# A change to a kernel

A Trainium2 kernel in Tile for eight cores. Each change is traced through the code before it is run; then its result is given, and at the end why.

## The inputs

From the reference program:

~~~python
kernel_name = 'mk_recurrent_d1_jaxref_r4_f62941'
~~~

The reference program's inputs, by name, type and shape, before any split over the cores:

~~~text
L0_attn_x: bfloat16 [2, 2048, 512]
L0_attn_conv_w: bfloat16 [512, 1, 4]
L0_attn_conv_b: bfloat16 [512]
L0_attn_xproj_w: bfloat16 [160, 512]
L0_attn_dtproj_w: bfloat16 [512, 128]
L0_attn_dtproj_b: bfloat16 [512]
L0_attn_A_log: bfloat16 [512, 16]
L0_attn_D_param: bfloat16 [512]
L0_ffn_wg: bfloat16 [512, 8]
L0_ffn_fc1_w: bfloat16 [8, 512, 2048]
L0_ffn_fc1_b: bfloat16 [8, 2048]
L0_ffn_fc2_w: bfloat16 [8, 2048, 512]
L0_ffn_fc2_b: bfloat16 [8, 512]
~~~

## The kernel

This version passes the check below. Parts that the changes do not touch are left out, as marked.

~~~python
from contextlib import ExitStack
import numpy as np
import concourse.bass as bass
import concourse.tile as tile
from concourse import mybir
from concourse.libnrt import (
    PhysicalAddress,
    get_dma_mask_from_physical,
    logical_to_physical_core_id,
)
F32 = mybir.dt.float32
BF16 = mybir.dt.bfloat16
I32 = mybir.dt.int32
U32 = mybir.dt.uint32
AF = mybir.ActivationFunctionType
OP = mybir.AluOpType
AX = mybir.AxisListType
POOL = mybir.EngineType.Pool
NR = 8
S = 4096
D = 512
NS = 16
E = 8
CAP = 1024
HID = 2048
TOK = 512
T = 2048
EPS = 1e-5
TCH = 1024
NCH = T // TCH
N_ARMS = 256
# ... lines 32 to 44 left out
def _bits(mask):
    return [e for e in range(16) if mask >> e & 1]
def _spread(src, dsts):
    routes = {d: get_dma_mask_from_physical(src, d) for d in dsts}
    per = 16 // len(dsts)
# ... lines 50 to 60 left out
class Arm:
    def __init__(self, arm):
        self.me = arm.logical % NR
        base = arm.logical - self.me
        self.phys = [
            logical_to_physical_core_id(base + r, arm.node_id_4 & 1, trn_type="TRN2")
            for r in range(NR)
        ]
    def spread(self, ranks):
        m = _spread(self.phys[self.me], [self.phys[r] for r in ranks])
        return {r: m[self.phys[r]] for r in ranks}
    def xfer(self, src, dst, rank, mask, sem):
        pa = PhysicalAddress.from_phys(self.phys[rank])
        return bass.RemoteDMATransfer(
            dma_engine_mask=mask,
            srcs=[src],
            dsts=[bass.Dst(dst, rid=pa.rid, pnc=pa.pnc, write_sem=sem.sem)],
            alu_op=bass.HOSTGEN_ALU_COPY,
        )
def kernel(tc, ins, outs):
    nc = tc.nc
    x = ins["L0_attn_x"]
    out = outs[0]
    xf = x[:, :, :].rearrange("b t d -> (b t) d")
    of = out[:, :, :].rearrange("b t d -> (b t) d")
    bcd = nc.dram_tensor("bcd", [32, T], BF16)
    eod = nc.dram_tensor("eod", [E * CAP, D], BF16)
    fin_d = [nc.dram_tensor(f"fin_d{j}", [NR, 128 * D], BF16) for j in range(4)]
    cnp = np.zeros((128, 385), np.float32)
    cnp[:, 0:128] = np.eye(128)
    cnp[:, 128:256] = np.tril(np.ones((128, 128)), -1)
    cnp[:, 256:384] = np.arange(128)[None, :]
    cnp[:, 384] = np.arange(128)
    c_all = nc.inline_tensor(cnp, name="c_all")
    pid_s = nc.sync.partition_id()
    pid_v = nc.vector.partition_id()
    with ExitStack() as es:
        cst = es.enter_context(tc.tile_pool(name="cst", bufs=1))
        wk = es.enter_context(tc.tile_pool(name="wk", bufs=2))
        ps = es.enter_context(tc.tile_pool(name="ps", bufs=2, space=bass.MemoryType.PSUM))
        info_all = cst.tile([128, 8, 16], F32, name="info_all")
        u2 = cst.tile([128, 4, TOK], BF16, name="u2")
        xna = cst.tile([128, 4, TOK], BF16, name="xna")
        dta = cst.tile([128, T], BF16, name="dta")
        yx = cst.tile([128, 4, 4, 128], BF16, name="yx")
        cc = es.enter_context(
            tc.collective(
                replica_groups=[list(range(8))],
                shared_outs=[info_all[:], u2[:], xna[:], dta[:], yx[:], bcd[:, :], eod[:, :]] + [f[:, :] for f in fin_d],
                sems=11,
            )
        )
        s_info, s_dt, s_u, s_eo, s_y, s_bc, s_x = cc.sems[:7]
        s_fin = cc.sems[7:]
        es.enter_context(tc.manual_schedule())
        nc.scalar.preload_act_table_set("natural_log_exp_and_others")
        ones512 = cst.tile([128, 512], BF16, name="ones512")
        nc.vector.memset(ones512[:], 1.0)
        ones = ones512[:, 0:128]
        def keep_warm(n):
            pw = ps.tile([128, 512], F32, name="pw", tag="y", bufs=1)
            for _ in range(n):
                nc.tensor.matmul(pw[:], ones, ones512[:], start=True, stop=True)
        keep_warm(7)
        xt = cst.tile([128, 4, D], BF16, name="xt")
        for j in range(4):
            nc.sync.dma_start(out=xt[:, j, :], in_=xf[bass.ds(pid_s * TOK + j * 128, 128), :])
        call = cst.tile([128, 385], F32, name="call")
        nc.scalar.dma_start(out=call[:], in_=c_all[:, :])
        rampf = call[:, 256:384]
        wgt = cst.tile([128, 4, E], BF16, name="wgt")
        nc.scalar.dma_start(out=wgt[:], in_=ins["L0_ffn_wg"][:, :].rearrange("(k p) e -> p k e", p=128))
        cw = cst.tile([128, 16], BF16, name="cw")
# ... lines 134 to 137 left out
        xh = cst.tile([3, D], BF16, name="xh")
        nc.sync.dma_start(out=xh[:], in_=xf[bass.ds((pid_s * TOK + (S - 3)) % S, 3), :])
        xpw = cst.tile([128, 2, D], BF16, name="xpw", tag="c1")
        nc.scalar.dma_start(out=xpw[:, 0, :], in_=ins["L0_attn_xproj_w"][0:128, :])
        nc.scalar.dma_start(out=xpw[0:32, 1, :], in_=ins["L0_attn_xproj_w"][128:160, :])
        small = cst.tile([128, 6], BF16, name="small")
        nc.sync.dma_start(out=small[:, 0:4], in_=ins["L0_attn_conv_b"][:].rearrange("(k p) -> p k", p=128))
        dtw = cst.tile([128, 128], BF16, name="dtw")
        nc.sync.dma_start(out=dtw[:], in_=ins["L0_attn_dtproj_w"][:, :])
        b1r = cst.tile([16, 128], BF16, name="b1r")
        nc.sync.dma_start(out=b1r[:], in_=ins["L0_ffn_fc1_b"][0, :].rearrange("(m p) -> m p", p=128))
        nc.sync.dma_start(out=small[:, 4:5], in_=ins["L0_attn_dtproj_b"][:].rearrange("(k p) -> p k", p=128))
        alog = cst.tile([128, NS], BF16, name="alog")
        nc.sync.dma_start(out=alog[:], in_=ins["L0_attn_A_log"][:, :])
        b2r = cst.tile([1, D], BF16, name="b2r")
        nc.sync.dma_start(out=b2r[:], in_=ins["L0_ffn_fc2_b"][:, :])
        nc.sync.dma_start(out=small[:, 5:6], in_=ins["L0_attn_D_param"][:].rearrange("(k p) -> p k", p=128))
        w1 = cst.tile([128, 4, HID], BF16, name="w1")
        w2 = cst.tile([128, 16, D], BF16, name="w2")
        bigA = cst.tile([128, 4, 2048], BF16, name="bigA", tag="h1")
        seg = cst.tile([128, 8, 64], BF16, name="seg")
        nc.gpsimd.memset(seg[:], 1.0)
        nc.gpsimd.memset(seg[:, :, 0:1], 0.0)
        epst = cst.tile([128, 1], F32, name="epst")
        nc.vector.memset(epst[:], EPS)
        ident = cst.tile([128, 128], BF16, name="ident")
        nc.vector.tensor_copy(ident[:], call[:, 0:128])
        tri = cst.tile([128, 128], BF16, name="tri")
        nc.vector.tensor_copy(tri[:], call[:, 128:256])
        pidf = cst.tile([128, 1], F32, name="pidf")
        nc.vector.tensor_copy(pidf[:], call[:, bass.ds(pid_v + 256, 1)])
        hmask = cst.tile([128, 1], F32, name="hmask")
# ... lines 170 to 172 left out
        cwf = cst.tile([128, 16], F32, name="cwf")
# ... lines 174 to 177 left out
        NCOL = 32
        ohlo = cst.tile([128, 128, NCOL], BF16, name="ohlo", tag="g1")
        nc.gpsimd.tensor_copy(ohlo[:], rampf.unsqueeze(2).to_broadcast([128, 128, NCOL]))
        xT = bigA[:, 0, :].rearrange("p (k t) -> p k t", k=4)
        mv = cst.tile([128, 5, 2], F32, name="mv")
        for j in range(4):
            st = wk.tile([128, 6], F32, name="st", tag="st")
            nc.vector.bn_stats(st[:], xt[:, j, :])
            nc.vector.bn_aggr(mv[:, j, :], st[:])
            pt = ps.tile([128, 4, 128], BF16, name="pt", tag="tp")
# ... lines 188 to 190 left out
        st = wk.tile([128, 6], F32, name="st", tag="st")
# ... lines 192 to 194 left out
        lv = cst.tile([128, 5], F32, name="lv")
        rst = cst.tile([128, 5], F32, name="rst")
        nmt = cst.tile([128, 5], F32, name="nmt")
# ... lines 198 to 200 left out
        pr = ps.tile([128, 512], F32, name="pr", tag="fo", bufs=1)
# ... lines 202 to 208 left out
        xpT = cst.tile([128, 4, 160], BF16, name="xpT")
        pts = []
        for h in range(2):
            pt = ps.tile([128, 2, 160], BF16, name="pt", tag="fc", bufs=3)
# ... lines 213 to 217 left out
        ptw = ps.tile([128, 144], BF16, name="ptw", tag="fc", bufs=3)
# ... lines 219 to 221 left out
        dtwT = cst.tile([128, 128], BF16, name="dtwT")
        b1 = cst.tile([128, 16], F32, name="b1")
        xn = bigA[:, 1, :].rearrange("p (k t) -> p k t", k=4)
        def normalize(eng, j):
            if eng is nc.scalar:
                eng.activation(xn[:, j, :], xt[:, j, :], AF.Identity, bias=nmt[:, j : j + 1], scale=rst[:, j : j + 1])
            else:
                eng.tensor_scalar(xn[:, j, :], xt[:, j, :], rst[:, j : j + 1], nmt[:, j : j + 1], OP.mult, OP.add)
        normalize(nc.scalar, 0)
        normalize(nc.scalar, 1)
        csb = cst.tile([128, 8], F32, name="csb")
        nc.vector.tensor_copy(csb[:], pr[:, 32:40])
        lg = cst.tile([128, 4, 8], F32, name="lg")
        lt = cst.tile([128, 4, 8], F32, name="lt")
# ... lines 236 to 241 left out
        info = cst.tile([128, 4, 4], F32, name="info")
# ... lines 243 to 245 left out
        mx = cst.tile([128, 4, 8], F32, name="mx")
        ix = cst.tile([128, 4, 8], U32, name="ix")
# ... lines 248 to 254 left out
        )
        cc.wait_inc(s_info, inc, acquire=[info_all[:]])
        normalize(nc.vector, 2)
        normalize(nc.vector, 3)
# ... lines 259 to 261 left out
        ex = cst.tile([128, 4, 8], F32, name="ex")
        nc.vector.tensor_tensor(ex[:], mx[:], mx[:, :, 0:1].to_broadcast([128, 4, 8]), OP.subtract)
        rsh = cst.tile([128, 2], F32, name="rsh")
        nc.vector.tensor_scalar(rsh[:, 0:1], rst[:, 4:5], hmask[:], None, OP.mult)
        nc.vector.tensor_scalar(rsh[:, 1:2], nmt[:, 4:5], hmask[:], None, OP.mult)
        xhn = cst.tile([3, D], BF16, name="xhn")
        nc.vector.tensor_scalar(xhn[:], xh[:], rsh[0:3, 0:1], rsh[0:3, 1:2], OP.mult, OP.add)
        smf = cst.tile([128, 6], F32, name="smf")
        nc.vector.tensor_copy(smf[:], small[:])
        ddiag = cst.tile([128, 128], BF16, name="ddiag")
# ... lines 272 to 274 left out
        rampb = cst.tile([128, 128], BF16, name="rampb")
# ... lines 276 to 279 left out
        zz = cst.tile([128, 4], F32, name="zz")
        nc.vector.tensor_reduce(zz[:], ex[:], AX.X, OP.add)
        nc.vector.reciprocal(zz[:], zz[:])
        gp = cst.tile([128, 4, 2], F32, name="gp")
        nc.vector.tensor_tensor(gp[:], ex[:, :, 0:2], zz[:].unsqueeze(2).to_broadcast([128, 4, 2]), OP.mult)
        gs = cst.tile([128, 4], F32, name="gs")
        nc.vector.tensor_tensor(gs[:], gp[:, :, 0], gp[:, :, 1], OP.add)
        nc.vector.tensor_scalar(gs[:], gs[:], 1e-9, None, OP.max)
        nc.vector.reciprocal(gs[:], gs[:])
        nc.vector.tensor_tensor(gp[:], gp[:], gs[:].unsqueeze(2).to_broadcast([128, 4, 2]), OP.mult)
        nc.scalar.copy(dtwT[:], ptw[:, 0:128])
        nc.scalar.copy(b1[:], ptw[:, 128:144])
        xnT = cst.tile([128, 4, 4 + TOK], BF16, name="xnT", tag="a2")
        for j in range(4):
            pt = ps.tile([128, 4, 128], BF16, name="pt", tag="tp")
            for k in range(4):
                nc.tensor.transpose(pt[:, k, :], xn[:, j, k * 128 : (k + 1) * 128], ident[:])
            nc.scalar.copy(xnT[:, :, 4 + j * 128 : 4 + (j + 1) * 128], pt[:])
        pth = ps.tile([128, 4, 4], BF16, name="pth", tag="tp")
        for k in range(4):
            nc.tensor.transpose(pth[:, k, 0:3], xhn[0:3, k * 128 : (k + 1) * 128], ident[0:3, 0:3])
        nc.scalar.copy(xnT[:, :, 1:4], pth[:, :, 0:3])
        nc.scalar.preload_act_table_set("silu_and_others")
        usend = bigA[:, 3, :].rearrange("p (k t) -> p k t", k=4)
        ia = info_all[:].rearrange("p r (j v) -> p (r j) v", v=4)
        oho = cst.tile([128, 2, NCOL], BF16, name="oho")
        nc.vector.tensor_scalar(oho[:], ia[:, :, 0:2].rearrange("p c s -> p s c"), pidf[:], None, OP.is_equal)
        ohof = oho[:].rearrange("p s c -> p (s c)")
        pp = ps.tile([128, 512], F32, name="pp", tag="fo", bufs=1)
        pdt = ps.tile([128, 512], F32, name="pdt", tag="tp")
        pbc = ps.tile([128, 512], F32, name="pbc", tag="tp")
        def proj(k):
            nc.tensor.matmul(pdt[:], xpT[:, k, 0:128], usend[:, k, :], start=(k == 0), stop=(k == 3))
            nc.tensor.matmul(pbc[0:32, :], xpT[:, k, 128:160], usend[:, k, :], start=(k == 0), stop=(k == 3))
        nc.tensor.matmul(pp[:, 0:64], ones, ohof, start=True, stop=True)
        nc.tensor.matmul(pp[:, 64:128], tri[:], ohof, start=True, stop=True)
        for k in range(4):
            pc = ps.tile([128, 512], F32, name="pc", tag="fc", bufs=3)
            for j in range(4):
                nc.tensor.matmul(pc[:], cdiag[:, k * 4 + j, :], xnT[:, k, 1 + j : 1 + j + TOK], start=(j == 0), stop=(j == 3))
            nc.scalar.activation(usend[:, k, :], pc[:], AF.Silu, bias=smf[:, k : k + 1], scale=1.0)
            if k > 0:
                proj(k - 1)
        proj(3)
        dts = cst.tile([128, TOK], BF16, name="dts")
        nc.scalar.copy(dts[:], pdt[:])
        bcs = cst.tile([32, TOK], BF16, name="bcs")
        nc.scalar.copy(bcs[:], pbc[0:32, :])
        nc.scalar.preload_act_table_set("softplus")
        for raw in tc.SwitchCoreId([POOL], n=N_ARMS):
            arm = Arm(raw)
            b, q = arm.me // 4, arm.me % 4
            grp = [4 * b + i for i in range(4)]
            m = arm.spread(grp)
            cc.remote_dma_fused([arm.xfer(dts[:], dta[:, q * TOK : (q + 1) * TOK], g, m[g], s_dt) for g in grp])
            cc.remote_dma_fused([arm.xfer(bcs[:], bcd[:, q * TOK : (q + 1) * TOK], g, m[g], s_bc) for g in grp])
        cc.wait_inc(s_dt, 16, acquire=[dta[:]])
        cc.wait_inc(s_bc, 16, acquire=[bcd[:, :]])
        delta = cst.tile([128, T], F32, name="delta")
        du = cst.tile([128, T], BF16, name="du")
        vals = cst.tile([128, 5, NCOL], BF16, name="vals")
# ... lines 341 to 344 left out
        iso = cst.tile([128, 64], F32, name="iso")
        nc.vector.tensor_tensor_scan(iso[:], seg[:, 0, :], pp[:, 0:64], 0.0, OP.mult, OP.add)
        lo1 = cst.tile([128, 64], F32, name="lo1")
        nc.vector.tensor_tensor(lo1[:], iso[:], pp[:, 64:128], OP.subtract)
        km = cst.tile([128, 64], F32, name="km")
        nc.vector.scalar_tensor_tensor(km[:], lo1[:], float(CAP), ohof, OP.is_le, OP.mult)
        nc.vector.tensor_tensor(km[:], km[:], lo1[:], OP.mult)
        pos = cst.tile([128, 32], F32, name="pos")
        nc.vector.scalar_tensor_tensor(pos[:], km[:, 0:32], -1.0, km[:, 32:64], OP.add, OP.add)
        posi = cst.tile([128, 32], I32, name="posi")
        nc.vector.tensor_copy(posi[:], pos[:])
        hii = cst.tile([128, 32], I32, name="hii")
        loi = cst.tile([128, 32], I32, name="loi")
        nc.vector.tensor_scalar(loi[:], posi[:], 127, None, OP.bitwise_and)
        nc.vector.tensor_scalar(hii[:], posi[:], 7, None, OP.arith_shift_right)
        hif = cst.tile([128, 32], F32, name="hif")
        nc.vector.tensor_copy(hif[:], hii[:])
        rh = cst.tile([128, 6, 8, NCOL], BF16, name="rh", tag="r1")
        ohhi = cst.tile([128, 8, NCOL], BF16, name="ohhi")
# ... lines 364 to 372 left out
        lob = cst.tile([128, NCOL], BF16, name="lob")
        nc.vector.tensor_copy(lob[:], loi[:])
        psl = ps.tile([128, 512], F32, name="psl", tag="fo", bufs=1)
# ... lines 376 to 382 left out
        for c in range(NCOL):
            nc.tensor.matmul(psl[:, 0:48], ohlo[:, :, c], rh[:, :, :, c], start=(c == 0), stop=(c == NCOL - 1))
        sl = cst.tile([128, 6, 8], F32, name="sl")
        nc.vector.tensor_copy(sl[:].rearrange("p v h -> p (v h)"), psl[:, 0:48])
        sli = cst.tile([128, 8], I32, name="sli")
        nc.vector.scalar_tensor_tensor(sli[:], sl[:, 1, :], 128.0, sl[:, 0, :], OP.mult, OP.add)
        xg = cst.tile([128, 8, D], BF16, name="xg", tag="g2")
        def gather_x(i):
            nc.gpsimd.indirect_dma_start(
                out=xg[:, i, :],
                out_offset=None,
                in_=xf,
                in_offset=bass.IndirectOffsetOnAxis(ap=sli[:, i : i + 1], axis=0),
            )
        gather_x(0)
        gather_x(1)
        for raw in tc.SwitchCoreId([POOL], n=N_ARMS):
            arm = Arm(raw)
            b, q = arm.me // 4, arm.me % 4
            grp = [4 * b + i for i in range(4)]
            m = arm.spread(grp)
            cc.remote_dma_fused([arm.xfer(usend[:, g % 4, :], u2[:, q, :], g, m[g], s_u) for g in grp])
        cc.wait_inc(s_u, 16, acquire=[u2[:]])
        for i in range(2, 8):
            gather_x(i)
        for raw in tc.SwitchCoreId([POOL], n=N_ARMS):
            arm = Arm(raw)
            b, q = arm.me // 4, arm.me % 4
            grp = [4 * b + i for i in range(4)]
            m = arm.spread(grp)
            cc.remote_dma_fused([arm.xfer(xnT[:, g % 4, 4 : 4 + TOK], xna[:, q, :], g, m[g], s_x) for g in grp])
        cc.wait_inc(s_x, 16, acquire=[xna[:]])
        rg = cst.tile([128, 8], F32, name="rg")
        nmg = cst.tile([128, 8], F32, name="nmg")
        nc.vector.tensor_tensor(rg[:], sl[:, 2, :], sl[:, 3, :], OP.add)
        nc.vector.tensor_tensor(nmg[:], sl[:, 4, :], sl[:, 5, :], OP.add)
        for c in range(4):
            if c == 0:
                pd01 = ps.tile([128, 1024], F32, name="pd01", tag="y", bufs=1)
            if c < 2:
                pd = pd01[:, c * 512 : (c + 1) * 512]
            else:
                pdx = ps.tile([128, 512], F32, name="pdx", tag="fc", bufs=3)
                pd = pdx[:]
            nc.tensor.matmul(pd, dtwT[:], dta[:, c * 512 : (c + 1) * 512], start=True, stop=True)
            if c == 1:
                nc.scalar.activation(delta[:, 0:1024], pd01[:], AF.Softplus, bias=smf[:, 4:5], scale=1.0)
            if c >= 2:
                nc.scalar.activation(delta[:, c * 512 : (c + 1) * 512], pd, AF.Softplus, bias=smf[:, 4:5], scale=1.0)
        def xg_norm(i):
            nc.vector.tensor_scalar(xg[:, i, :], xg[:, i, :], rg[:, i : i + 1], nmg[:, i : i + 1], OP.mult, OP.add)
        for i in range(4):
            xg_norm(i)
        aneg = cst.tile([128, NS], F32, name="aneg")
        nc.scalar.activation(aneg[:], alog[:], AF.Exp)
        nc.vector.tensor_scalar(aneg[:], aneg[:], -1.0, None, OP.mult)
        for c in range(2):
            slc = slice(c * 512, (c + 1) * 512)
            nc.vector.tensor_tensor(du[:, slc], delta[:, slc], u2[:, c, :], OP.mult)
        def du_rest():
            for c in range(2, 4):
                slc = slice(c * 512, (c + 1) * 512)
                nc.vector.tensor_tensor(du[:, slc], delta[:, slc], u2[:, c, :], OP.mult)
        def load_w2(m):
            nc.sync.dma_start(
                out=w2[:, m * 4 : m * 4 + 4, :],
                in_=ins["L0_ffn_fc2_w"][0, m * 512 : (m + 1) * 512, :].rearrange("(m p) d -> p m d", p=128),
            )
        hst = cst.tile([128, NS], F32, name="hst")
        bcv = bcd[:, :].rearrange("(k n) t -> n k t", k=2)
        units = [(c, n) for c in range(NCH) for n in range(NS)]
        NU = len(units)
        st_at, st_hc, st_bc = {}, {}, {}
        yps = {}
        pending = []
        now = [0]
        def defer(n, fn):
            pending.append((now[0] + n, len(pending), fn))
        ysb = {}
        def emit_exp(u):
            c, n = units[u]
            at = wk.tile([128, TCH], F32, name="at", tag="at", bufs=6)
            nc.scalar.activation(at[:], delta[:, c * TCH : (c + 1) * TCH], AF.Exp, scale=aneg[:, n : n + 1])
            st_at[u] = at
        def emit_bc(u):
            c, n = units[u]
            bc = wk.tile([128, 2, TCH], BF16, name="bc", tag="bc", bufs=5)
            nc.sync.dma_start(out=bc[:], in_=bcv[n : n + 1, :, c * TCH : (c + 1) * TCH].to_broadcast([128, 2, TCH]))
            st_bc[u] = bc
        def emit_scan(u):
            c, n = units[u]
            t0 = c * TCH
            bc = st_bc[u]
            nc.vector.tensor_tensor(bc[:, 0, :], du[:, t0 : t0 + TCH], bc[:, 0, :], OP.mult)
            hh = wk.tile([128, TCH], BF16, name="hh", tag="hh", bufs=3)
            init = 0.0 if c == 0 else hst[:, n : n + 1]
            nc.vector.tensor_tensor_scan(hh[:], st_at[u][:], bc[:, 0, :], init, OP.mult, OP.add)
            hc = bc[:, 1, :]
            nc.gpsimd.tensor_tensor(hc, hh[:], bc[:, 1, :], OP.mult)
            if c + 1 < NCH:
                nc.gpsimd.tensor_copy(hst[:, n : n + 1], hh[:, TCH - 1 : TCH])
            st_hc[u] = hc
        def emit_y(u):
            c, n = units[u]
            if n == 0:
                yps[c] = ps.tile([128, TCH], F32, name="yps", tag="y", bufs=1)
            for j in range(TCH // 512):
                nc.tensor.matmul(
                    yps[c][:, j * 512 : (j + 1) * 512],
                    ident[:],
                    st_hc[u][:, j * 512 : (j + 1) * 512],
                    start=(n == 0),
                    stop=False,
                )
            if n == NS - 1:
                for j in range(TCH // 512):
                    nc.tensor.matmul(
                        yps[c][:, j * 512 : (j + 1) * 512], ddiag[:], xna[:, c * (TCH // 512) + j, :], start=False, stop=True
                    )
                ysb[c] = wk.tile([128, TCH], BF16, name="ysb", tag="ysb", bufs=1)
                for j in range(TCH // 512):
                    nc.scalar.copy(ysb[c][:, j * 512 : (j + 1) * 512], yps[c][:, j * 512 : (j + 1) * 512])
        rowb = cst.tile([128, 2, 4], I32, name="rowb")
        gvb = cst.tile([128, 2, 4], F32, name="gvb")
        y1 = {}
        def combine_side():
            oh = cst.tile([128, 8, 2, NCOL], BF16, name="oh")
            for s in range(2):
                nc.vector.tensor_tensor(
                    oh[:, :, s, :],
                    ia[:, :, s].unsqueeze(1).to_broadcast([128, 8, NCOL]),
                    rampf[:, 0:8].unsqueeze(2).to_broadcast([128, 8, NCOL]),
                    OP.is_equal,
                )
            yield 0.7
            ohf = oh[:].rearrange("p e s c -> p (e s c)")
            pq = ps.tile([128, 512], F32, name="pq", tag="tp")
            nc.tensor.matmul(pq[:], ones, ohf, start=True, stop=True)
            pf = ps.tile([128, 512], F32, name="pf", tag="fo", bufs=1)
            nc.tensor.matmul(pf[:], tri[:], ohf, start=True, stop=True)
            isc = cst.tile([128, 512], F32, name="isc", tag="c1")
            nc.vector.tensor_tensor_scan(
                isc[:], seg[:].rearrange("p e c -> p (e c)"), pq[:], 0.0, OP.mult, OP.add
            )
            yield 1.0
            own = bass.ds(pid_v * 4, 4)
            lo = cst.tile([128, 8, 2, 4], F32, name="lo")
            ke = cst.tile([128, 8, 2, 4], F32, name="ke")
            iv = isc[:].rearrange("p (e s c) -> p e s c", e=8, s=2)
            pv = pf[:].rearrange("p (e s c) -> p e s c", e=8, s=2)
            nc.vector.tensor_copy(ke[:], oh[:, :, :, own])
            nc.vector.tensor_tensor(lo[:], iv[:, :, :, own], pv[:, :, :, own], OP.subtract)
            nc.vector.scalar_tensor_tensor(ke[:], lo[:], float(CAP), ke[:], OP.is_le, OP.mult)
            le = cst.tile([128, 8, 8], F32, name="le")
            nc.vector.scalar_tensor_tensor(
                le[:],
                rampf[:, 0:8].unsqueeze(2).to_broadcast([128, 8, 8]),
                float(CAP),
                lo[:].rearrange("p e s c -> p e (s c)"),
                OP.mult,
                OP.add,
            )
            kev = ke[:].rearrange("p e s c -> p e (s c)")
            nc.vector.tensor_tensor(le[:], le[:], kev, OP.mult)
            rowf = cst.tile([128, 8], F32, name="rowf")
            nc.vector.tensor_reduce(rowf[:], le[:].rearrange("p e c -> p c e"), AX.X, OP.add)
            val = cst.tile([128, 8], F32, name="val")
            nc.vector.tensor_reduce(val[:], kev.rearrange("p e c -> p c e"), AX.X, OP.add)
            nc.vector.tensor_scalar(rowf[:], rowf[:], 1.0, 0.0, OP.subtract, OP.max)
            nc.vector.tensor_copy(rowb[:].rearrange("p s c -> p (s c)"), rowf[:])
            yield 1.5
            nc.vector.scalar_tensor_tensor(
                gvb[:], gp[:].rearrange("p c s -> p s c"), 0.5, val[:].rearrange("p (s c) -> p s c", s=2), OP.mult, OP.mult
            )
            yield 1.5
            yield 0.2
        xgT = cst.tile([128, 4, CAP], BF16, name="xgT", tag="g3")
        eo = cst.tile([128, 8, D], BF16, name="eo", tag="g1")
        eod_v = eod[:, :].rearrange("(r i p) f -> i p r f", r=8, p=128)
        eo_inc = []
        def gather_t(h):
            for i in range(4 * h, 4 * h + 4):
                pt = ps.tile([128, 4, 128], BF16, name="pt", tag="tp")
                for k in range(4):
                    nc.tensor.transpose(pt[:, k, :], xg[:, i, k * 128 : (k + 1) * 128], ident[:])
                nc.scalar.copy(xgT[:, :, i * 128 : (i + 1) * 128], pt[:])
                yield 0.6
        def fc1(h, hT):
            for m in range(16):
                pf = ps.tile([128, 512], F32, name="pf", tag="fc", bufs=3)
                for k in range(4):
                    nc.tensor.matmul(
                        pf[:], w1[:, k, m * 128 : (m + 1) * 128], xgT[:, k, h * 512 : (h + 1) * 512], start=(k == 0), stop=(k == 3)
                    )
                nc.scalar.activation(hT[:, m, :], pf[:], AF.Gelu, bias=b1[:, m : m + 1], scale=1.0)
                yield 0.86
        def fc2(h, hT):
            for i in range(4):
                po = ps.tile([128, 512], F32, name="po", tag="fo", bufs=1)
                nc.tensor.matmul(po[:], ones512[0:1, 0:128], b2r[:], start=True, stop=False)
                for m in range(16):
                    nc.tensor.matmul(po[:], hT[:, m, i * 128 : (i + 1) * 128], w2[:, m, :], start=False, stop=(m == 15))
                    if m % 4 == 3 and m < 15:
                        yield 0.86
                g = h * 4 + i
                nc.scalar.copy(eo[:, g, :], po[:])
                defer(3, lambda g=g: eo_send(g))
                yield 0.86
        def eo_send(g):
            eo_inc.append(
                cc.remote_dma_broadcast_einops(eod_v[g], eo[:, g, :], remote_sem=s_eo, repeat="R p f -> S p R f")
            )
        fin_t = cst.tile([128, 2064], BF16, name="fin_t", tag="a2")
        fin = fin_t[:, 0:2048].rearrange("p (j d) -> p j d", j=4)
        e01 = cst.tile([128, 4, 2, D], BF16, name="e01", tag="g2")
        def combine_gather():
            cc.wait_inc(s_eo, sum(eo_inc), acquire=[eod[:, :]])
            for j in range(4):
                for s in range(2):
                    nc.gpsimd.indirect_dma_start(
                        out=e01[:, j, s, :],
                        out_offset=None,
                        in_=eod[:, :],
                        in_offset=bass.IndirectOffsetOnAxis(ap=rowb[:, s, j : j + 1], axis=0),
                    )
        cmb = {}
        def combine_a(j):
            m0 = wk.tile([128, D], F32, name="m0", tag="az", bufs=2)
            nc.scalar.mul(m0[:], e01[:, j, 0, :], gvb[:, 0, j : j + 1])
            mo = wk.tile([128, D], F32, name="mo", tag="rl", bufs=2)
            nc.vector.scalar_tensor_tensor(mo[:], e01[:, j, 1, :], gvb[:, 1, j : j + 1], m0[:], OP.mult, OP.add)
            nc.scalar.activation(m0[:], mo[:], AF.Tanh)
            cmb[j] = (m0, mo)
        def combine_b(j):
            m0, mo = cmb[j]
            nc.vector.scalar_tensor_tensor(e01[:, j, 0, :], m0[:], 1.0, mo[:], OP.add, OP.mult)
        def y_transpose(c):
            y1[c] = cst.tile([128, TCH // 128, 128], BF16, name=f"y1_{c}", tag=("r1", "c1")[c])
            for j in range(TCH // 512):
                pt = ps.tile([128, 4, 128], BF16, name="pt", tag="tp")
                for i in range(4):
                    nc.tensor.transpose(pt[:, i, :], ysb[c][:, (j * 4 + i) * 128 : (j * 4 + i + 1) * 128], ident[:])
                nc.scalar.copy(y1[c][:, j * 4 : j * 4 + 4, :], pt[:])
        def y_send(c):
            for raw in tc.SwitchCoreId([POOL], n=N_ARMS):
                arm = Arm(raw)
                b, q = arm.me // 4, arm.me % 4
                for j in range(TCH // 512):
                    own = 4 * b + c * (TCH // 512) + j
                    mask = get_dma_mask_from_physical(arm.phys[arm.me], arm.phys[own])
                    cc.remote_dma_fused([arm.xfer(y1[c][:, j * 4 : j * 4 + 4, :], yx[:, q, :, :], own, mask, s_y)])
        def final(j):
            fv = fin[:, j, :]
            nc.vector.tensor_tensor(
                fv.rearrange("p (q d) -> p q d", q=4), e01[:, j, 0, :].rearrange("p (q d) -> p q d", q=4), yx[:, :, j, :], OP.mult
            )
            nc.vector.tensor_tensor(fv, fv, xt[:, j, :], OP.add)
            for raw in tc.SwitchCoreId([POOL], n=N_ARMS):
                arm = Arm(raw)
                mask = get_dma_mask_from_physical(arm.phys[arm.me], arm.phys[0])
                dst = fin_d[j][arm.me : arm.me + 1, :].rearrange("o (p d) -> (o p) d", p=128)
                cc.remote_dma_fused([arm.xfer(fv, dst, 0, mask, s_fin[j])])
        hT0 = cst.tile([128, 16, 512], BF16, name="hT0")
        hT1 = cst.tile([128, 16, 512], BF16, name="hT1", tag="h1")
        hT = [hT0, hT1]
        def lane_gelu():
            yield from fc1(0, hT[0])
            yield from fc1(1, hT[1])
        def lane_plain():
            yield "x1"
            yield from gather_t(1)
            yield "h0"
            yield from combine_side()
            yield from fc2(0, hT[0])
            yield "h1"
            yield from fc2(1, hT[1])
        gl, pl = lane_gelu(), lane_plain()
        n_gelu = 0
        plain_next = None
        plain_alive = True
        def step_gelu():
            return next(gl, None) is not None
        def step_plain():
            nonlocal plain_next, plain_alive
            if not plain_alive:
                return None
            if plain_next == "x1" and now[0] < 2:
                return None
            if plain_next == "h0" and n_gelu < 16:
                return None
            if plain_next == "h1" and n_gelu < 32:
                return None
            plain_next = next(pl, None)
            if plain_next is None:
                plain_alive = False
                return None
            return 0.0 if isinstance(plain_next, str) else plain_next
        GRP = 5
        LAG = 2
        AHEAD = 2
        QUOTA = {4: 1, 0: 2, 1: 2, 2: 3, 3: 3}
        for u in range(AHEAD):
            emit_bc(u)
        emit_exp(0)
        for _ in gather_t(0):
            pass
        for v in range(1, GRP):
            emit_exp(v)
        combine_set = False
        def run_pending():
            while True:
                due = sorted([e for e in pending if e[0] <= now[0]])
                if not due:
                    return
                for e in due:
                    pending.remove(e)
                    e[2]()
        for u in range(NU + LAG):
            now[0] = u
            run_pending()
            if u % GRP == GRP - 1:
# ... lines 704 to 711 left out
            if u == 2:
                for i in range(4, 8):
                    xg_norm(i)
            if u == 6:
                du_rest()
            if u >= LAG:
                emit_y(u - LAG)
            budget = 2.6
            for _ in range(QUOTA[u % GRP]):
                if step_gelu():
                    n_gelu += 1
                    budget -= 0.86
            while budget > 0:
                cost = step_plain()
                if cost is None:
                    break
                budget -= cost
            if u == NS - 1 + LAG:
                defer(2, lambda: y_transpose(0))
                defer(3, lambda: y_send(0))
            if n_gelu == 32 and not plain_alive and not combine_set:
                combine_set = True
                defer(5, combine_gather)
                for j in range(4):
                    defer(8 + j, lambda j=j: combine_a(j))
                    defer(9 + j, lambda j=j: combine_b(j))
        now[0] = 10**6
        run_pending()
        assert combine_set
        run_pending()
        y_transpose(1)
        y_send(1)
        cc.wait_inc(s_y, 64, acquire=[yx[:]])
        for j in range(4):
            final(j)
        ofv = of.rearrange("(r j t) d -> j r (t d)", r=8, j=4)
        with tc.If(nc.partition_id() == 0):
            for j in range(4):
                cc.wait_inc(s_fin[j], 4 * 16 + 4 * 8, acquire=[fin_d[j][:, :]])
                for b in range(2):
                    eng = nc.sync if b % 2 else nc.scalar
                    eng.dma_start(out=ofv[j, 4 * b : 4 * b + 4, :], in_=fin_d[j][4 * b : 4 * b + 4, :])
~~~

## The check

Each version is built for the chip and then run in the instruction-level simulator with its race detector on. The run must end, and the outputs must be finite and agree with the reference within bounds. A version can fail by a data race, a semaphore race, a deadlock, NaN or inf, wrong values, a read of memory that it has not written, or a refusal by the build. The simulator fills memory that was never written with NaN and refuses most reads of bytes that still belong to an earlier tile. Tile gives a tile its slot at its first write; tiles of one tag take their slots in the order in which the code first writes them, while other ready work may be reordered; a deadlock over slots is found when the kernel is built.

## Change 1, to the kernel above

~~~diff
--- before.py
+++ after.py
@@ -83,7 +83,7 @@
     out = outs[0]
     xf = x[:, :, :].rearrange("b t d -> (b t) d")
     of = out[:, :, :].rearrange("b t d -> (b t) d")
-    bcd = nc.dram_tensor("bcd", [32, T], BF16)
+    bcd = [nc.dram_tensor(f"bcd{c}", [32, TCH], BF16) for c in range(NCH)]
     eod = nc.dram_tensor("eod", [E * CAP, D], BF16)
     fin_d = [nc.dram_tensor(f"fin_d{j}", [NR, 128 * D], BF16) for j in range(4)]
     cnp = np.zeros((128, 385), np.float32)
@@ -99,18 +99,20 @@
         wk = es.enter_context(tc.tile_pool(name="wk", bufs=2))
         ps = es.enter_context(tc.tile_pool(name="ps", bufs=2, space=bass.MemoryType.PSUM))
         info_all = cst.tile([128, 8, 16], F32, name="info_all")
-        u2 = cst.tile([128, 4, TOK], BF16, name="u2")
-        xna = cst.tile([128, 4, TOK], BF16, name="xna")
-        dta = cst.tile([128, T], BF16, name="dta")
+        u2 = [cst.tile([128, TCH], BF16, name=f"u2_{c}") for c in range(NCH)]
+        xna = [cst.tile([128, TCH], BF16, name=f"xna_{c}") for c in range(NCH)]
+        dta = [cst.tile([128, TCH], BF16, name=f"dta_{c}") for c in range(NCH)]
         yx = cst.tile([128, 4, 4, 128], BF16, name="yx")
         cc = es.enter_context(
             tc.collective(
                 replica_groups=[list(range(8))],
-                shared_outs=[info_all[:], u2[:], xna[:], dta[:], yx[:], bcd[:, :], eod[:, :]] + [f[:, :] for f in fin_d],
+                shared_outs=[info_all[:], yx[:], eod[:, :]]
+                + [t[:] for t in u2 + xna + dta]
+                + [f[:, :] for f in fin_d + bcd],
                 sems=11,
             )
         )
-        s_info, s_dt, s_u, s_eo, s_y, s_bc, s_x = cc.sems[:7]
+        s_info, s_eo, s_y, s_dt, s_bc, s_u, s_rest = cc.sems[:7]
         s_fin = cc.sems[7:]
         es.enter_context(tc.manual_schedule())
         nc.scalar.preload_act_table_set("natural_log_exp_and_others")
@@ -295,6 +297,7 @@
             for k in range(4):
                 nc.tensor.transpose(pt[:, k, :], xn[:, j, k * 128 : (k + 1) * 128], ident[:])
             nc.scalar.copy(xnT[:, :, 4 + j * 128 : 4 + (j + 1) * 128], pt[:])
+            keep_warm(2)
         pth = ps.tile([128, 4, 4], BF16, name="pth", tag="tp")
         for k in range(4):
             nc.tensor.transpose(pth[:, k, 0:3], xhn[0:3, k * 128 : (k + 1) * 128], ident[0:3, 0:3])
@@ -311,13 +314,14 @@
         def proj(k):
             nc.tensor.matmul(pdt[:], xpT[:, k, 0:128], usend[:, k, :], start=(k == 0), stop=(k == 3))
             nc.tensor.matmul(pbc[0:32, :], xpT[:, k, 128:160], usend[:, k, :], start=(k == 0), stop=(k == 3))
-        nc.tensor.matmul(pp[:, 0:64], ones, ohof, start=True, stop=True)
-        nc.tensor.matmul(pp[:, 64:128], tri[:], ohof, start=True, stop=True)
         for k in range(4):
             pc = ps.tile([128, 512], F32, name="pc", tag="fc", bufs=3)
             for j in range(4):
                 nc.tensor.matmul(pc[:], cdiag[:, k * 4 + j, :], xnT[:, k, 1 + j : 1 + j + TOK], start=(j == 0), stop=(j == 3))
             nc.scalar.activation(usend[:, k, :], pc[:], AF.Silu, bias=smf[:, k : k + 1], scale=1.0)
+            if k == 0:
+                nc.tensor.matmul(pp[:, 0:64], ones, ohof, start=True, stop=True)
+                nc.tensor.matmul(pp[:, 64:128], tri[:], ohof, start=True, stop=True)
             if k > 0:
                 proj(k - 1)
         proj(3)
@@ -326,15 +330,23 @@
         bcs = cst.tile([32, TOK], BF16, name="bcs")
         nc.scalar.copy(bcs[:], pbc[0:32, :])
         nc.scalar.preload_act_table_set("softplus")
-        for raw in tc.SwitchCoreId([POOL], n=N_ARMS):
-            arm = Arm(raw)
+        def to_group(arm, items):
             b, q = arm.me // 4, arm.me % 4
             grp = [4 * b + i for i in range(4)]
             m = arm.spread(grp)
-            cc.remote_dma_fused([arm.xfer(dts[:], dta[:, q * TOK : (q + 1) * TOK], g, m[g], s_dt) for g in grp])
-            cc.remote_dma_fused([arm.xfer(bcs[:], bcd[:, q * TOK : (q + 1) * TOK], g, m[g], s_bc) for g in grp])
-        cc.wait_inc(s_dt, 16, acquire=[dta[:]])
-        cc.wait_inc(s_bc, 16, acquire=[bcd[:, :]])
+            c, o = q // 2, (q % 2) * TOK
+            for src, dst, sem in items:
+                cc.remote_dma_fused([arm.xfer(src(g), dst[c][:, o : o + TOK], g, m[g], sem) for g in grp])
+        def src_u(g):
+            return usend[:, g % 4, :]
+        def src_x(g):
+            return xnT[:, g % 4, 4 : 4 + TOK]
+        for raw in tc.SwitchCoreId([POOL], n=N_ARMS):
+            arm = Arm(raw)
+            if arm.me % 4 < 2:
+                to_group(arm, [(lambda g: dts[:], dta, s_dt), (lambda g: bcs[:], bcd, s_bc)])
+        cc.wait_inc(s_dt, 8, acquire=[dta[0][:]])
+        cc.wait_inc(s_bc, 8, acquire=[bcd[0][:, :]])
         delta = cst.tile([128, T], F32, name="delta")
         du = cst.tile([128, T], BF16, name="du")
         vals = cst.tile([128, 5, NCOL], BF16, name="vals")
@@ -398,37 +410,49 @@
         gather_x(1)
         for raw in tc.SwitchCoreId([POOL], n=N_ARMS):
             arm = Arm(raw)
-            b, q = arm.me // 4, arm.me % 4
-            grp = [4 * b + i for i in range(4)]
-            m = arm.spread(grp)
-            cc.remote_dma_fused([arm.xfer(usend[:, g % 4, :], u2[:, q, :], g, m[g], s_u) for g in grp])
-        cc.wait_inc(s_u, 16, acquire=[u2[:]])
+            if arm.me % 4 < 2:
+                to_group(arm, [(src_u, u2, s_u)])
+        cc.wait_inc(s_u, 8, acquire=[u2[0][:]])
         for i in range(2, 8):
             gather_x(i)
         for raw in tc.SwitchCoreId([POOL], n=N_ARMS):
             arm = Arm(raw)
-            b, q = arm.me // 4, arm.me % 4
-            grp = [4 * b + i for i in range(4)]
-            m = arm.spread(grp)
-            cc.remote_dma_fused([arm.xfer(xnT[:, g % 4, 4 : 4 + TOK], xna[:, q, :], g, m[g], s_x) for g in grp])
-        cc.wait_inc(s_x, 16, acquire=[xna[:]])
+            if arm.me % 4 < 2:
+                to_group(arm, [(src_x, xna, s_rest)])
+            else:
+                to_group(
+                    arm,
+                    [
+                        (lambda g: dts[:], dta, s_rest),
+                        (lambda g: bcs[:], bcd, s_rest),
+                        (src_u, u2, s_rest),
+                        (src_x, xna, s_rest),
+                    ],
+                )
+        cc.wait_inc(s_rest, 40, acquire=[t[:] for t in xna] + [dta[1][:], u2[1][:], bcd[1][:, :]])
         rg = cst.tile([128, 8], F32, name="rg")
         nmg = cst.tile([128, 8], F32, name="nmg")
         nc.vector.tensor_tensor(rg[:], sl[:, 2, :], sl[:, 3, :], OP.add)
         nc.vector.tensor_tensor(nmg[:], sl[:, 4, :], sl[:, 5, :], OP.add)
-        for c in range(4):
-            if c == 0:
-                pd01 = ps.tile([128, 1024], F32, name="pd01", tag="y", bufs=1)
-            if c < 2:
-                pd = pd01[:, c * 512 : (c + 1) * 512]
+        def delta_of(c, tag):
+            if tag == "y":
+                pd01 = ps.tile([128, TCH], F32, name="pd01", tag="y", bufs=1)
+                pds = [pd01[:, j * 512 : (j + 1) * 512] for j in range(2)]
             else:
-                pdx = ps.tile([128, 512], F32, name="pdx", tag="fc", bufs=3)
-                pd = pdx[:]
-            nc.tensor.matmul(pd, dtwT[:], dta[:, c * 512 : (c + 1) * 512], start=True, stop=True)
-            if c == 1:
-                nc.scalar.activation(delta[:, 0:1024], pd01[:], AF.Softplus, bias=smf[:, 4:5], scale=1.0)
-            if c >= 2:
-                nc.scalar.activation(delta[:, c * 512 : (c + 1) * 512], pd, AF.Softplus, bias=smf[:, 4:5], scale=1.0)
+                pds = [ps.tile([128, 512], F32, name="pdx", tag="fc", bufs=3)[:] for j in range(2)]
+            for j in range(2):
+                nc.tensor.matmul(pds[j], dtwT[:], dta[c][:, j * 512 : (j + 1) * 512], start=True, stop=True)
+            if tag == "y":
+                nc.scalar.activation(delta[:, c * TCH : (c + 1) * TCH], pd01[:], AF.Softplus, bias=smf[:, 4:5], scale=1.0)
+            else:
+                for j in range(2):
+                    t0 = c * TCH + j * 512
+                    nc.scalar.activation(delta[:, t0 : t0 + 512], pds[j], AF.Softplus, bias=smf[:, 4:5], scale=1.0)
+        def du_of(c):
+            for j in range(2):
+                t0 = c * TCH + j * 512
+                nc.vector.tensor_tensor(du[:, t0 : t0 + 512], delta[:, t0 : t0 + 512], u2[c][:, j * 512 : (j + 1) * 512], OP.mult)
+        delta_of(0, "y")
         def xg_norm(i):
             nc.vector.tensor_scalar(xg[:, i, :], xg[:, i, :], rg[:, i : i + 1], nmg[:, i : i + 1], OP.mult, OP.add)
         for i in range(4):
@@ -436,20 +460,14 @@
         aneg = cst.tile([128, NS], F32, name="aneg")
         nc.scalar.activation(aneg[:], alog[:], AF.Exp)
         nc.vector.tensor_scalar(aneg[:], aneg[:], -1.0, None, OP.mult)
-        for c in range(2):
-            slc = slice(c * 512, (c + 1) * 512)
-            nc.vector.tensor_tensor(du[:, slc], delta[:, slc], u2[:, c, :], OP.mult)
-        def du_rest():
-            for c in range(2, 4):
-                slc = slice(c * 512, (c + 1) * 512)
-                nc.vector.tensor_tensor(du[:, slc], delta[:, slc], u2[:, c, :], OP.mult)
+        du_of(0)
         def load_w2(m):
             nc.sync.dma_start(
                 out=w2[:, m * 4 : m * 4 + 4, :],
                 in_=ins["L0_ffn_fc2_w"][0, m * 512 : (m + 1) * 512, :].rearrange("(m p) d -> p m d", p=128),
             )
         hst = cst.tile([128, NS], F32, name="hst")
-        bcv = bcd[:, :].rearrange("(k n) t -> n k t", k=2)
+        bcv = [b[:, :].rearrange("(k n) t -> n k t", k=2) for b in bcd]
         units = [(c, n) for c in range(NCH) for n in range(NS)]
         NU = len(units)
         st_at, st_hc, st_bc = {}, {}, {}
@@ -466,8 +484,8 @@
             st_at[u] = at
         def emit_bc(u):
             c, n = units[u]
-            bc = wk.tile([128, 2, TCH], BF16, name="bc", tag="bc", bufs=5)
-            nc.sync.dma_start(out=bc[:], in_=bcv[n : n + 1, :, c * TCH : (c + 1) * TCH].to_broadcast([128, 2, TCH]))
+            bc = wk.tile([128, 2, TCH], BF16, name="bc", tag="bc", bufs=4)
+            nc.sync.dma_start(out=bc[:], in_=bcv[c][n : n + 1, :, :].to_broadcast([128, 2, TCH]))
             st_bc[u] = bc
         def emit_scan(u):
             c, n = units[u]
@@ -477,8 +495,8 @@
             hh = wk.tile([128, TCH], BF16, name="hh", tag="hh", bufs=3)
             init = 0.0 if c == 0 else hst[:, n : n + 1]
             nc.vector.tensor_tensor_scan(hh[:], st_at[u][:], bc[:, 0, :], init, OP.mult, OP.add)
-            hc = bc[:, 1, :]
-            nc.gpsimd.tensor_tensor(hc, hh[:], bc[:, 1, :], OP.mult)
+            hc = wk.tile([128, TCH], BF16, name="hc", tag="hc", bufs=6)
+            nc.gpsimd.tensor_tensor(hc[:], hh[:], bc[:, 1, :], OP.mult)
             if c + 1 < NCH:
                 nc.gpsimd.tensor_copy(hst[:, n : n + 1], hh[:, TCH - 1 : TCH])
             st_hc[u] = hc
@@ -497,7 +515,7 @@
             if n == NS - 1:
                 for j in range(TCH // 512):
                     nc.tensor.matmul(
-                        yps[c][:, j * 512 : (j + 1) * 512], ddiag[:], xna[:, c * (TCH // 512) + j, :], start=False, stop=True
+                        yps[c][:, j * 512 : (j + 1) * 512], ddiag[:], xna[c][:, j * 512 : (j + 1) * 512], start=False, stop=True
                     )
                 ysb[c] = wk.tile([128, TCH], BF16, name="ysb", tag="ysb", bufs=1)
                 for j in range(TCH // 512):
@@ -575,7 +593,7 @@
                         pf[:], w1[:, k, m * 128 : (m + 1) * 128], xgT[:, k, h * 512 : (h + 1) * 512], start=(k == 0), stop=(k == 3)
                     )
                 nc.scalar.activation(hT[:, m, :], pf[:], AF.Gelu, bias=b1[:, m : m + 1], scale=1.0)
-                yield 0.86
+                yield 1.06
         def fc2(h, hT):
             for i in range(4):
                 po = ps.tile([128, 512], F32, name="po", tag="fo", bufs=1)
@@ -583,11 +601,11 @@
                 for m in range(16):
                     nc.tensor.matmul(po[:], hT[:, m, i * 128 : (i + 1) * 128], w2[:, m, :], start=False, stop=(m == 15))
                     if m % 4 == 3 and m < 15:
-                        yield 0.86
+                        yield 1.06
                 g = h * 4 + i
                 nc.scalar.copy(eo[:, g, :], po[:])
-                defer(3, lambda g=g: eo_send(g))
-                yield 0.86
+                defer(4, lambda g=g: eo_send(g))
+                yield 1.06
         def eo_send(g):
             eo_inc.append(
                 cc.remote_dma_broadcast_einops(eod_v[g], eo[:, g, :], remote_sem=s_eo, repeat="R p f -> S p R f")
@@ -607,15 +625,16 @@
                     )
         cmb = {}
         def combine_a(j):
-            m0 = wk.tile([128, D], F32, name="m0", tag="az", bufs=2)
-            nc.scalar.mul(m0[:], e01[:, j, 0, :], gvb[:, 0, j : j + 1])
-            mo = wk.tile([128, D], F32, name="mo", tag="rl", bufs=2)
-            nc.vector.scalar_tensor_tensor(mo[:], e01[:, j, 1, :], gvb[:, 1, j : j + 1], m0[:], OP.mult, OP.add)
-            nc.scalar.activation(m0[:], mo[:], AF.Tanh)
+            if j == 0:
+                cmb["t"] = cst.tile([128, 4, D], F32, name="cmt", tag="g3")
+            m0, mo = cmb["t"][:, j % 2, :], cmb["t"][:, 2 + j % 2, :]
+            nc.scalar.mul(m0, e01[:, j, 0, :], gvb[:, 0, j : j + 1])
+            nc.vector.scalar_tensor_tensor(mo, e01[:, j, 1, :], gvb[:, 1, j : j + 1], m0, OP.mult, OP.add)
+            nc.scalar.activation(m0, mo, AF.Tanh)
             cmb[j] = (m0, mo)
         def combine_b(j):
             m0, mo = cmb[j]
-            nc.vector.scalar_tensor_tensor(e01[:, j, 0, :], m0[:], 1.0, mo[:], OP.add, OP.mult)
+            nc.vector.scalar_tensor_tensor(e01[:, j, 0, :], m0, 1.0, mo, OP.add, OP.mult)
         def y_transpose(c):
             y1[c] = cst.tile([128, TCH // 128, 128], BF16, name=f"y1_{c}", tag=("r1", "c1")[c])
             for j in range(TCH // 512):
@@ -678,7 +697,7 @@
                 return None
             return 0.0 if isinstance(plain_next, str) else plain_next
         GRP = 5
-        LAG = 2
+        LAG = 4
         AHEAD = 2
         QUOTA = {4: 1, 0: 2, 1: 2, 2: 3, 3: 3}
         for u in range(AHEAD):
@@ -689,6 +708,7 @@
         for v in range(1, GRP):
             emit_exp(v)
         combine_set = False
+        budget = 0.0
         def run_pending():
             while True:
                 due = sorted([e for e in pending if e[0] <= now[0]])
@@ -712,15 +732,17 @@
             if u == 2:
                 for i in range(4, 8):
                     xg_norm(i)
-            if u == 6:
-                du_rest()
+            if u == 8:
+                delta_of(1, "fc")
+            if u == 10:
+                du_of(1)
             if u >= LAG:
                 emit_y(u - LAG)
-            budget = 2.6
+            budget += 2.45
             for _ in range(QUOTA[u % GRP]):
                 if step_gelu():
                     n_gelu += 1
-                    budget -= 0.86
+                    budget -= 1.06
             while budget > 0:
                 cost = step_plain()
                 if cost is None:
~~~

### Trace

1. Hunks in order.
 - `bcd`, `u2`, `xna`, `dta` become lists of two halves, each TCH=1024 wide. `shared_outs` lists the halves, and the semaphores are renamed, with `s_rest` replacing `s_x`.
 - `keep_warm(2)` is added four times (PSUM tag "y").
 - The `pp` matmuls (tag "fo") move behind the k=0 `pc` group.
 - `to_group` sends quarters with q<2 on `s_dt`/`s_bc`/`s_u`. All the rest go on `s_rest`, with waits of 8, 8, 8 and 40.
 - `delta_of` and `du_of` replace the delta loop and `du_rest`. Half 1 is computed at u=8 and u=10, using tag "fc".
 - `bc` goes from 5 bufs to 4, and a new tile `hc` has 6 bufs.
 - The ddiag matmul reads `xna[c]`.
 - `fc1` and `fc2` yield 1.06 instead of 0.86, and the eo send is deferred by 4.
 - The `combine_a` scratch becomes one tile `cmt`, tag "g3".
 - `LAG` goes from 2 to 4.
 - `budget` starts at 0.0 before the loop, and `budget += 2.45` replaces `budget = 2.6`.

2. Semaphore counts. Before, four senders gave 16, so one transfer gives 4 (16 engines over 4 destinations). `s_dt`, `s_bc` and `s_u` now have two senders each, giving 8. On `s_rest`, senders q=0,1 give one transfer each and q=2,3 give four each: 2+8=10 transfers, or 40. Could 40 be met early? It is the whole sum, so every transfer has landed. The acquire list names both `xna` halves and half 1 of `dta`, `u2` and `bcd`. Offsets: q=3 gives c=1, o=512, inside 1024. The counts agree. `_spread` is partly left out.

3. Reads of the halves. `delta_of(0, "y")` reads `dta[0]` after `s_dt`; `du_of(0)` reads `u2[0]` after `s_u`. `delta_of(1, "fc")` and `du_of(1)` come after the `s_rest` wait in the code. The lines that emit exp and scan (704 to 711) are left out, but units 16 to 31 use half 1, which is written at u=8 and u=10. With groups of five, exp 16 would fall in the group emitted around u=14. Nothing printed breaks this.

4. PSUM. Banks: "tp" 2, "fc" 3, "fo" 1, "y" 2 (pd01 is 4096 B), sum 8. `pw` is [128,512] in "y", written only by TensorE; each new `pw` follows the former on the same queue, then `pd01`, then `yps`. In `delta_of(1, "fc")` the two `pdx` tiles are first written in allocation order and each is read by a Softplus. `pp` has its own bank, so moving it between the k=0 and k=1 groups clears no bits of `pc`, `pdt` or `pbc`.

5. SBUF slots. `hc` adds 6×2048 = 12288 B. Dropping one `bc` saves 4096 B, and dropping "az" and "rl" saves 2×2×2048 = 8192 B. The net change is zero. At trip u the live `hc` tiles are u-4 to u, which is five of six. `bc` now ends its life at the gpsimd multiply, and with AHEAD=2 about three are live of four.

6. `cmt`: 4×512×4 = 8192 B, the same as `xgT` (4×1024×2). Its first write comes with `combine_a(0)`, after all of fc1 has been emitted. Reuse of half j%2: b0 is emitted before a2, since b0 is due at 9 and a2 at 10. That is ordered.

7. Does the plain lane still finish before `assert combine_set`? Plain costs: 2.4 for the gather, 4.9 for combine_side, 2×16×1.06 = 33.92 for fc2, sum 41.22. Gelu costs 33.92. The total 75.14 is below 31×2.45 = 75.95, so the lane ends at u=30 of 35. The last eo send is due no later than u=34 and `combine_gather` at 35, so `sum(eo_inc)` has all its terms.

8. The end is satisfied, but what about the order in the middle? `fc1(1)` reads `xgT[:, k, 512:1024]`. Those columns are written by `gather_t(1)`, four tiles i=4..7, one per plain step, at 0.6 each. The marker "h0" guards fc2 only. `step_gelu` has no guard on `gather_t(1)`, so the budget alone decides which comes first.

9. Run by hand, gelu steps first in each trip (`QUOTA` 2,2,3,3,1 for u%5 = 0..4).
 - u=0: 2.45-2.12 = 0.33. The plain step returns "x1" at cost 0; the next is blocked since now<2. n_gelu=2.
 - u=1: 0.33+0.33 = 0.66, blocked. n_gelu=4.
 - u=2: 0.66+2.45-3.18 = -0.07, no plain step. n_gelu=7.
 - u=3: -0.07-0.73 = -0.80, none. n_gelu=10.
 - u=4: -0.80+1.39 = 0.59, tile 4 emitted, -0.01. n_gelu=11.
 - u=5: 0.32, tile 5, -0.28. n_gelu=13.
 - u=6: 0.05, tile 6, -0.55. n_gelu=15.
 - u=7: three gelu steps, numbers 16, 17 and 18. The budget becomes -1.28, so no plain step.

10. Step 17 is the first of `fc1(1)`, m=0. `yield from fc1(0, hT[0])` has 16 yields, so the 17th `next` enters the second call. Its matmul reads columns 512:1024 for every k. Tile 7, columns 896:1024, has not been emitted. u=8 gives -2.01, u=9 -0.62, u=10 -0.29, u=11 +0.04, and only there is tile 7 written by `nc.scalar.copy(xgT[:, :, i * 128 : (i + 1) * 128], pt[:])`. By then 26 gelu steps have been emitted, so m=0..9 of half 1 have read the gap.

11. Could dependency tracking put the copy first? The read precedes the write in the code, so the tracked edge is write-after-read: the copy waits for the matmuls. The opposite order is excluded. In the earlier version the trip budget was reset to 2.6: at u=2, 2.6-2.58 = 0.02 already allowed tile 4, u=3 tile 5, and u=4 with 1.74 left allowed tiles 6 and 7, before step 17. The carried debt is what delays them.

12. What do those bytes hold? `xgT` is in tag "g3" of `cst` and the printed lines show no earlier writer of that tag; `gather_t(0)` writes columns 0:512 only. They are therefore unwritten, NaN in the simulator. If a left-out line gave an earlier tile the slot, they would belong to that tile, and the read is refused too.

13. Ranking. The read of `xgT[:, :, 896:1024]` by the matmuls of `fc1(1)` at u=7 is fixed by the emission order and so happens on every schedule. NaN in `hT1`, `eo` and the output would follow from it. No race, count or slot fault was found ahead of it. The forecast is a failure by a read of memory not yet written.

Verdict before the run: it reads memory that it has not written, or goes out of bounds (chance of passing: 4 in 100).

### Result

The version read memory that it had not written, or went out of bounds.

~~~text
concourse.bass_interp.WorkerFailure: Worker process crashed during simulation: 1 (exit code 1), 2 (exit code 1), 3 (exit code 1), 4 (exit code 1), 5 (exit code 1), 6 (exit code 1), 7 (exit code 1), 8 (exit code 1)
Worker 1 raised RuntimeError: Attempt to read data for sbuf tensor xgT_1586 (id: 91) accessed memory that's partially uninitialized
(The other workers' errors are in this exception's `raised`, and on stderr.)
~~~

## Trying a fix

Steps 9 to 12 found this fault: the refused tensor `xgT_1586` (id: 91) is `xgT`, and its uninitialized part is columns 896:1024, read by gelu step 17. A repair must put tile 7 before `fc1(1)`; doing so at that call keeps the carried budget and holds for any cost.

~~~diff
--- before.py
+++ after.py
@@ -665,10 +665,13 @@
         hT1 = cst.tile([128, 16, 512], BF16, name="hT1", tag="h1")
         hT = [hT0, hT1]
+        gather_rest = gather_t(1)
         def lane_gelu():
             yield from fc1(0, hT[0])
+            for _ in gather_rest:
+                pass
             yield from fc1(1, hT[1])
         def lane_plain():
             yield "x1"
-            yield from gather_t(1)
+            yield from gather_rest
             yield "h0"
             yield from combine_side()
~~~

At u=7 the 17th gelu step first drains the shared generator, so tile 7 is written before `fc1(1)` reads it; `xg_norm(7)` came at u=2. The plain lane then goes on to "h0". Charged work falls by 0.6 to 74.54, still ending at u=30, and no tile or slot is added. The main risk is a second fault behind the first, in the split exchange or in the left-out lines 704 to 711. Chance of passing: 82 in 100.

The patched version passed the check.

The pass confirms that draining the shared generator before `fc1(1)` closes the fault, and that nothing else fails the check; the patched version was not run on a chip. It is a cure: all four tiles are emitted before their first reader, whatever the budget does. The one thing given up is in the accounting: tile 7's 0.6 goes uncharged. The other lines of the change stand, none tested alone.

## Why change 1 failed

Dependencies are tracked in the order of emission, which the code fixes: a read emitted before its writer gets no edge to it, only a write-after-read edge that holds the writer back. `QUOTA` fixed the trip of each gelu step, and after the `"x1"` gate `budget` set the trip of each tile; nothing in `step_gelu` waited for `gather_t(1)`. Before the change, `budget = 2.6` was reset each trip, so all four tiles were out by u=4, at 11 gelu steps.

A chip would be harmed too (not run): the matmuls would take whatever SBUF held.

The trace in hindsight. The forecast was right. Steps 8 to 11 decided it: the unguarded `step_gelu`, then the budget by hand. Recounted, u=0 to 11 agree, as do the 26 gelu steps and m=0..9.

Step 8 is false in "guards fc2 only": `"h0"` stands before `combine_side()` too, so it holds that as well. It does not guard `fc1`, so the finding stands.

Steps 3 and 5 lean on the left-out lines around `emit_exp` and `emit_scan`, and step 2 on `_spread`. The pass of the patched version, which keeps those counts and slots, settles these for the simulator. Step 12's doubt about an earlier "g3" tile closes: the message says uninitialized. It names `xgT` but no columns; 896:1024 comes from the count in steps 9 and 10.

To carry over. When a change alters the costs, the quotas or the carry-over of a budget that interleaves emission lanes, step the counters by hand and check that each tile's writer is emitted before the other lane's first read, unless a gate enforces it.
